# A change to a kernel

A Trainium2 kernel in raw Bass. Each change is traced through the code before it is run; then its result is given, and at the end why.

## The inputs

From the reference program:

~~~python
kernel_name = 'mk_adj_ffn_d1_adj_r2_cf4da2'
~~~

The reference program's inputs, by name, type and shape:

~~~text
x: float32 [64, 128, 128]
adj: float32 [64, 128, 128]
L0_gnn_Wq: float32 [128, 128]
L0_gnn_bq: float32 [128]
L0_gnn_Wk: float32 [128, 128]
L0_gnn_bk: float32 [128]
L0_gnn_Wv: float32 [128, 128]
L0_gnn_bv: float32 [128]
L0_gnn_Wo: float32 [128, 128]
L0_gnn_bo: float32 [128]
L0_ffn_gate_w: float32 [128, 16]
L0_ffn_gate_b: float32 [16]
L0_ffn_w1: float32 [16, 128, 256]
L0_ffn_w2: float32 [16, 128, 256]
L0_ffn_w3: float32 [16, 256, 128]
~~~

## The kernel

This version passes the check below. Parts that the changes do not touch are left out, as marked.

~~~python
from contextlib import ExitStack
import concourse.bass as bass
from concourse import mybir
F32 = mybir.dt.float32
F32R = mybir.dt.float32r
BF16 = mybir.dt.bfloat16
I32 = mybir.dt.int32
U32 = mybir.dt.uint32
ALU = mybir.AluOpType
ACT = mybir.ActivationFunctionType
AX = mybir.AxisListType
P = 128
EPS = 1e-5
NEG = -9000000000000000.0
QUAD = 4
def static(v):
    return isinstance(v, int)
def wait(eng, sem, count):
    if not static(count) or count > 0:
        eng.wait_ge(sem, count)
def graph_attention_moe(nc, x, adj, wq, bq, wk, bk, wv, bv, wo, bo, gate_w, gate_b, w1, w2, w3, out):
    G, N, D = x.shape
    E, _, HID = w1.shape
    HEADS = 8
    HD = D // HEADS
    assert N == P and D == P and HID == 2 * P and HD == 16 and G % QUAD == 0
    QSCALE = float(HD) ** -0.5
    TOKENS = G * N
    TOPK = 2
    REGION = TOKENS + P
    ROW = D + 2
    NT_MAX = TOPK * TOKENS // P + E - 1
    RING = 16
    NT = -(-NT_MAX // RING) * RING
    FILL_ROW = E * REGION
    UP, DOWN = 2 * HID, 2 * D
    CHUNK = 4
    PAIRS = 8
    LAG = 4
    TILE_LOOP = RING + LAG
    NCHUNK = G // CHUNK
    X_START, X_FIRST = 4, 12
    STATS, APPLY, XT, QKV = 5, 4, 3, 2
    T_FIRST = -STATS
    T_LOOP = 18
    T_LOOP_END = T_LOOP + (G - STATS - T_LOOP) // QUAD * QUAD
    T_LAST = G - QUAD + 9
    assert T_LOOP_END > T_LOOP
    PIECE = E * UP // 64
    SPLIT_FIRST = X_FIRST - 2
    SPLIT_STEPS = T_LOOP_END - SPLIT_FIRST + (E * UP - (T_LOOP_END - SPLIT_FIRST) * PIECE) // (2 * PIECE)
    assert E * UP == G * N and UP == 2 * DOWN and SPLIT_FIRST < T_LOOP and SPLIT_FIRST + SPLIT_STEPS < T_LAST
    assert (T_LOOP_END - SPLIT_FIRST) % 2 == 0
    xs = nc.dram_tensor("slots", (E * REGION + P, ROW), F32, kind="Internal").ap()
    ys = nc.dram_tensor("expert_rows", (TOPK * TOKENS, D), F32, kind="Internal").ap()
    with ExitStack() as ctx:
        def sb(name, shape, dt=F32):
            return ctx.enter_context(nc.sbuf_tensor(name, shape, dt))
        def sem(name):
            return ctx.enter_context(nc.semaphore(name))
        bank = [ctx.enter_context(nc.psum_tensor(f"bank{i}", [P, 512], F32)) for i in range(8)]
        score_bank, pt_bank, misc_bank = bank[0:4], bank[4:6], bank[6:8]
        with ExitStack() as first_use:
            adj_all = first_use.enter_context(nc.sbuf_tensor("adj_all", [P, G * N], F32))
            w12_sb = first_use.enter_context(nc.sbuf_tensor("w12_sb", [P, E * UP], F32))
        w12_hi, w12_lo = sb("w12_hi", [P, E * UP], F32R), sb("w12_lo", [P, E * UP], F32R)
        w3_sb = sb("w3_sb", [P, E * DOWN])
        no_edge = sb("no_edge", [P, G * N], BF16)
        x_all = sb("x_all", [P, G * D])
        wq_sb, wk_sb, wv_sb, wo_sb = (sb(n, [P, D]) for n in ("wq_sb", "wk_sb", "wv_sb", "wo_sb"))
        gw_sb = sb("gw_sb", [P, E])
        bo_bc, bv_cols, gb_bc = sb("bo_bc", [P, D]), sb("bv_cols", [P, P]), sb("gb_bc", [P, E])
        bqkv = sb("bqkv", [P, 3])
        ident, neg_ident = sb("ident", [P, P]), sb("neg_ident", [P, P], BF16)
        before_bf, ones_bf = sb("before_bf", [P, P], BF16), sb("ones_bf", [P, P], BF16)
        head_of, parity = sb("head_of", [P, HEADS]), sb("parity", [P, 2])
        bk_parity, bq_scaled = sb("bk_parity", [P, 2]), sb("bq_scaled", [P, 1])
        neg_half = sb("neg_half", [P, 2])
        expert_iota, region_base = sb("expert_iota", [P, E]), sb("region_base", [P, E])
        stats, mean_var = sb("stats", [P, 2, 6]), sb("mean_var", [P, 2, 2, 2])
        var_eps, rstd = sb("var_eps", [P, 2, 2]), sb("rstd", [P, 2, 2])
        xn, xnT = sb("xn", [P, 2, D]), sb("xnT", [P, 2, P])
        qT, q_pairs, k_parity = sb("qT", [P, 2, P]), sb("q_pairs", [P, 2, 4, P]), sb("k_parity", [P, 2, 2, P])
        v_aug = sb("v_aug", [P, 4, HEADS, HD + 1])
        neg_max = sb("neg_max", [P, 2, HEADS])
        probs, probsT = sb("probs", [P, 2, HEADS, P]), sb("probsT", [P, HEADS, P])
        recip_sum, o_norm, o_T = sb("recip_sum", [P, HEADS]), sb("o_norm", [P, D]), sb("o_T", [P, P])
        x2n, x2n_kept, x2T = sb("x2n", [P, 4, D]), sb("x2n_kept", [P, 16, D]), sb("x2T", [P, P])
        logits = sb("logits", [P, QUAD, E])
        top_val, top_idx = sb("top_val", [P, QUAD, 8]), sb("top_idx", [P, QUAD, 8], U32)
        top_f = sb("top_f", [P, QUAD * TOPK])
        onehot, chosen = sb("onehot", [P, QUAD, TOPK, E]), sb("chosen", [P, QUAD, E], BF16)
        gap, gap_exp, gap_den = sb("gap", [P, QUAD]), sb("gap_exp", [P, QUAD]), sb("gap_den", [P, QUAD])
# ... lines 94 to 114 left out
        tile_out = probs[:, :, :, :].rearrange("p b h n -> p (b h) n")
        pair_rows = w12_sb[:, 0:PAIRS * CHUNK * TOPK * D].rearrange("p (r g d) -> p r g d", r=PAIRS, g=CHUNK)
        pair_sum = x2n_kept[:, 0:2 * CHUNK, :].rearrange("p (r g) d -> p r g d", r=2)
        s = {n: sem(n) for n in (
# ... lines 119 to 131 left out
            "passed_done", "table_psum", "table_f", "table_done", "regions_filled",
            "w12_hi_done", "w12_lo_done", "tile_T_psum", "tile_T_hi_done", "tile_T_lo_done", "gemm1_psum", "silu_done",
            "hidden_done", "hT_psum", "hT_done",
            "gemm2_psum", "tile_out_done", "pair_added", "sum_done", "out_stored", "apart",
        )}
        scattered = [sem(f"scattered{u}") for u in range(QUAD)]
        tile_loaded = [sem(f"tile_loaded{u}") for u in range(RING)]
        tile_scattered = [sem(f"tile_scattered{u}") for u in range(RING)]
        pair_loaded = [sem(f"pair_loaded{u}") for u in range(PAIRS)]
        def wait_apart(eng, semaphore, count):
            if static(count) and count <= 0:
                return
            eng.wait_ge(semaphore, count)
            eng.sem_inc(s["apart"], 1)
        def cols(tensor, g, width=D):
            return tensor[:, g * width:(g + 1) * width] if static(g) else tensor[:, bass.ds(g * width, width)]
        def kept_at(g):
            return x2n_kept[:, g % 16, :] if static(g) else x2n_kept[:, bass.ds(g % 16, 1), :].squeeze(1)
        def live(g):
            return not static(g) or 0 <= g < G
        def upto(count, most=G):
            return min(count, most) if static(count) else count
        def run_steps(eng, step):
            for t in range(T_FIRST, T_LOOP):
                step(t, t % QUAD)
            with eng.Fori(T_LOOP, T_LOOP_END - QUAD + 1, QUAD) as t:
                for k in range(QUAD):
                    step(t + k, (T_LOOP + k) % QUAD)
            for t in range(T_LOOP_END, T_LAST + 1):
                step(t, t % QUAD)
        def run_tiles(eng, tile_step):
            first, last = -2, NT + 3
            start = TILE_LOOP
            end = start + (NT - 2 - start) // RING * RING
            for t in range(first, start):
                tile_step(t, t % RING)
            with eng.Fori(start, end - RING + 1, RING) as t:
                for k in range(RING):
                    tile_step(t + k, (start + k) % RING)
            for t in range(end, last):
                tile_step(t, t % RING)
        def piece_of(t):
            i = t - SPLIT_FIRST
            if not static(i):
                return bass.ds(i * PIECE, PIECE)
            late = max(t - T_LOOP_END, 0)
            first = (i + late) * PIECE
            return slice(first, first + (2 if t >= T_LOOP_END else 1) * PIECE) if 0 <= i < SPLIT_STEPS else None
        def scatters(t, k):
            if static(t) and t >= G:
                return {0: (8, (0,)), 1: (9, (1, 2, 3))}.get(k, (0, ()))
            offset, us = {2: (10, (0,)), 3: (11, (1,)), 0: (12, (2,)), 1: (13, (3,))}[k]
            if static(t) and t >= G - 2:
                us = (0, 1) if k == 2 else (2, 3)
            return offset, us
        def quad_of(t, offset):
            if static(t):
                q = (t - offset) // QUAD
                return q if 0 <= q < G // QUAD else None
            return t
        def place_of(t, offset):
            return int(quad_of(t, offset) == G // QUAD - 1) if static(t) else 0
        def quad_count(t, offset, each=1):
            if static(t):
                return each * ((t - offset) // QUAD + 1)
            return (t - (offset - QUAD)) * each // QUAD if each % QUAD else (t - (offset - QUAD)) * (each // QUAD)
        block = ctx.enter_context(nc.Block())
        @block.sync
        def _(sp):
            x_v = x.rearrange("g n d -> n g d")
            adj_v = adj.rearrange("g n m -> n g m")
            xa = x_all[:, :].rearrange("p (g d) -> p g d", d=D)
            aa = adj_all[:, :].rearrange("p (g d) -> p g d", d=N)
            sp.dma_start(xa[:, 0:X_START, :], x_v[:, 0:X_START, :]).then_inc(s["x_start_loaded"], 16)
            for dst, src in ((wq_sb, wq), (wk_sb, wk), (wv_sb, wv), (wo_sb, wo), (gw_sb, gate_w)):
                sp.dma_start(dst[:, :], src).then_inc(s["small_loaded"], 16)
            for j, src in ((0, bq), (1, bk), (2, bv)):
                sp.dma_start(bqkv[:, j:j + 1], src.rearrange("(p a) -> p a", a=1)).then_inc(s["small_loaded"], 16)
            for dst, src in ((bo_bc, bo), (gb_bc, gate_b)):
                sp.dma_start(dst[:, :], src.rearrange("(a d) -> a d", a=1).to_broadcast([P, dst.shape[1]])
                             ).then_inc(s["small_loaded"], 16)
            sp.dma_start(xa[:, X_START:X_FIRST, :], x_v[:, X_START:X_FIRST, :]).then_inc(s["x_first_loaded"], 16)
            sp.dma_start(aa[:, 0:X_FIRST, :], adj_v[:, 0:X_FIRST, :]).then_inc(s["adj_first_loaded"], 16)
            sp.dma_start(xa[:, X_FIRST:G, :], x_v[:, X_FIRST:G, :]).then_inc(s["x_rest_loaded"], 16)
            sp.dma_start(aa[:, X_FIRST:G, :], adj_v[:, X_FIRST:G, :]).then_inc(s["adj_rest_loaded"], 16)
            w12_v = w12_sb[:, :].rearrange("p (e n) -> p e n", e=E)
            sp.dma_start(w12_v[:, :, 0:HID], w1.rearrange("e d h -> d e h")).then_inc(s["experts_loaded"], 16)
            sp.dma_start(w12_v[:, :, HID:UP], w2.rearrange("e d h -> d e h")).then_inc(s["experts_loaded"], 16)
            w3_v = w3_sb[:, :].rearrange("p (e n) -> p e n", e=E)
            for c in range(2):
# ... lines 222 to 228 left out
            for e in range(E):
                first = sp.snap(behind[e], min_val=e * REGION, max_val=e * REGION + TOKENS)
                sp.dma_start(xs[bass.ds(first, P), :], fill[:, :]).then_inc(s["regions_filled"], 16)
            for u in range(QUAD):
                sp.wait_ge(scattered[u], 16 * TOPK * (G // QUAD))
            sp.wait_ge(s["regions_filled"], 16 * (E + 1))
            sp.wait_ge(s["table_done"], 2)
            def load_tile(t, u, first_lap):
                if not first_lap:
                    wait_apart(sp, tile_scattered[u], t - u)
                row = sp.value_load(row_at[0:1, bass.ds(t, 1)], min_val=0, max_val=FILL_ROW)
                sp.dma_start(tile_in[:, u, :], xs[bass.ds(row, P), :]).then_inc(tile_loaded[u], 16)
            for t in range(RING):
                load_tile(t, t, True)
# ... lines 243 to 258 left out
        def _(pool):
# ... lines 260 to 275 left out
            g_.iota(dest[:, :, :], [[TOPK * P, QUAD], [1, TOPK]], base=0, channel_multiplier=TOPK,
                    allow_small_or_imprecise_dtypes=True).then_inc(s["const_zeroed"], 1)
            pool.wait_ge(s["const_zeroed"], 1)
            g_.affine_select(out=ident[:, :], in_=ident[:, :], compare_op=ALU.not_equal, fill=1.0, base=0,
                             pattern=[[-1, P]], channel_multiplier=1)
            g_.affine_select(out=before_bf[:, :], in_=before_bf[:, :], compare_op=ALU.is_gt, fill=0.0, base=0,
                             pattern=[[1, P]], channel_multiplier=-1)
            g_.affine_select(out=not_behind[:, :], in_=not_behind[:, :], compare_op=ALU.is_ge, fill=0.0, base=0,
                             pattern=[[1, E]], channel_multiplier=-1)
            g_.iota(fill[:, D + 1:D + 2].bitcast(I32), [[1, 1]], base=TOPK * TOKENS, channel_multiplier=1)
            g_.tensor_scalar(region_base[:, :], region_base[:, :], float(P), None, ALU.mult)
            g_.affine_select(out=head_of[:, :], in_=head_of[:, :], compare_op=ALU.is_ge, fill=0.0, base=0,
                             pattern=[[-HD, HEADS]], channel_multiplier=1).then_inc(s["const_zeroed"], 1)
            pool.wait_ge(s["const_zeroed"], 2)
            g_.affine_select(out=head_of[:, :], in_=head_of[:, :], compare_op=ALU.is_ge, fill=0.0, base=HD - 1,
                             pattern=[[HD, HEADS]], channel_multiplier=-1).then_inc(s["const_made"], 1)
            def fill_half(t, offset, h):
                q, half = quad_count(t, offset), slice(2 * h, 2 * h + 2)
                made = 2 * q - 1 + h if static(q) else (t - 8) // 2
                if h == 0:
                    pool.wait_ge(s["gates_done"], q)
                    pool.wait_ge(s["slot_done"], q)
                    wait_apart(pool, s["dest_done"], quad_count(t, offset + QUAD))
                for u in range(half.start, half.stop):
                    wait_apart(pool, scattered[u], quad_count(t, offset + QUAD, 16 * TOPK))
                at = place_of(t, offset)
                g_.tensor_copy(rows[:, half, :, D], gates[:, at, half, :])
                g_.tensor_copy(rows[:, half, :, D + 1].bitcast(I32), dest[:, half, :])
                g_.tensor_copy(slot_out[:, half, :], slot[:, at, half, :]).then_inc(s["rows_made"], 1)
                wait_apart(pool, s["rows_made"], made)
                if h == 1:
                    g_.tensor_scalar(dest[:, :, :], dest[:, :, :], float(QUAD * P * TOPK), None, ALU.add
                                     ).then_inc(s["dest_done"], 1)
            def scatter_rows(t, offset, u):
                g = t - offset + u if static(t) else t + (u - offset)
                wait_apart(pool, s["row_data"], g + 1)
                for c in range(TOPK):
                    g_.indirect_dma_start(
                        out=xs, out_offset=bass.IndirectOffsetOnAxis(ap=slot_out[:, u, c:c + 1], axis=0),
                        in_=rows[:, u, c, :], in_offset=None,
                        bounds_check=FILL_ROW - 1, oob_is_err=False).then_inc(scattered[u], 16)
            def step(t, k):
                if live(t + STATS) or live(t - 2):
                    b = (k + 1) % 2
                    if live(t + STATS):
                        wait_apart(pool, s["mv1_done"], t + STATS + 1)
                    if live(t - 2):
                        wait_apart(pool, s["mv2_done"], t - 1)
                    g_.tensor_scalar(var_eps[:, b, :], mean_var[:, b, :, 1], EPS, None, ALU.add
                                     ).then_inc(s["eps_done"], 1)
                    wait_apart(pool, s["eps_done"], t - T_FIRST + 1)
                    g_.tensor_tensor(rstd[:, b, :], var_eps[:, b, :], neg_half[:, :], ALU.pow
                                     ).then_inc(s["rstd_done"], 1)
                g = t + XT
                if live(g):
                    if static(t) and g == 0:
                        pool.wait_ge(s["bias_done"], 1)
                    pool.wait_ge(s["xn_done"], g + 1)
                    g_.tensor_tensor(cols(x_all, g), cols(x_all, g), bo_bc[:, :], ALU.add).then_inc(s["x_bo_done"], 1)
                offset, us = scatters(t, k)
                if quad_of(t, offset) is not None:
                    for u in us:
                        if u % 2 == 0:
                            fill_half(t, offset, u // 2)
                        scatter_rows(t, offset, u)
            run_steps(pool, step)
            def scatter_tile(t, u):
                wait_apart(pool, s["tile_out_done"], t + 1)
                g_.indirect_dma_start(
                    out=ys, out_offset=bass.IndirectOffsetOnAxis(ap=tile_in[:, u, D + 1:D + 2].bitcast(I32), axis=0),
                    in_=tile_out[:, u, :], in_offset=None,
                    bounds_check=TOPK * TOKENS - 1, oob_is_err=False).then_inc(tile_scattered[u], 16)
            with pool.Fori(0, NT - RING + 1, RING) as t:
                for u in range(RING):
                    scatter_tile(t + u, u)
        @block.vector
        def _(dve):
            v = nc.vector
            v.memset(q_pairs[:, :, :, :], 0.0)
            dve.wait_ge(s["const_made"], 1)
            v.tensor_reduce(parity[:, :], head_of[:, :].rearrange("p (j a) -> p a j", a=2), AX.X, ALU.add
                            ).then_inc(s["parity_done"], 1)
            v.tensor_scalar(neg_ident[:, :], ident[:, :], NEG, None, ALU.mult)
            v.tensor_copy(next_free[:, :], region_base[:, :])
            def mark_absent(first, last):
                v.tensor_scalar(no_edge[:, first * N:last * N], adj_all[:, first * N:last * N], 0.0, None, ALU.is_le
                                ).then_inc(s["mask_done"], 1)
            def route_top2(t, k):
                wait_apart(dve, s["logit_done"], t - 3)
                v.max(top_val[:, k, :], logits[:, k, :]).then_inc(s["top_val_done"], 1)
                wait_apart(dve, s["top_val_done"], t - 3)
                v.max_index(top_idx[:, k, :], top_val[:, k, :], logits[:, k, :]).then_inc(s["top_idx_done"], 1)
                if k == 3:
                    if quad_of(t, 11) is not None:
                        dve.wait_ge(s["gap_exp_done"], quad_count(t, 11))
                    v.tensor_tensor(gap[:, :], top_val[:, :, 1], top_val[:, :, 0], ALU.subtract
                                    ).then_inc(s["gap_done"], 1)
            def route_onehot(t):
                dve.wait_ge(s["top_idx_done"], t - 3)
                v.tensor_copy(top_f[:, :].rearrange("p (u c) -> p u c", c=TOPK), top_idx[:, :, 0:TOPK]
                              ).then_inc(s["top_f_done"], 1)
                dve.wait_ge(s["top_f_done"], quad_count(t, 7))
                v.tensor_tensor(onehot[:, :, :, :].rearrange("p u c e -> p (u c) e"),
                                expert_iota[:, :].unsqueeze(1).to_broadcast([P, QUAD * TOPK, E]),
                                top_f[:, :].unsqueeze(2).to_broadcast([P, QUAD * TOPK, E]), ALU.is_equal
                                ).then_inc(s["onehot_done"], 1)
                dve.wait_ge(s["onehot_done"], quad_count(t, 7))
                v.tensor_tensor(chosen[:, :, :], onehot[:, :, 0, :], onehot[:, :, 1, :], ALU.add
                                ).then_inc(s["chosen_done"], 1)
            def route_places(t, misc):
                q = quad_count(t, 8)
                rank = misc[:, 256:256 + (QUAD + 1) * E].rearrange("p (u e) -> p u e", e=E)
                dve.wait_ge(s["rank_psum"], q)
                wait(dve, s["free_done"], quad_count(t, 8 + QUAD))
                v.tensor_tensor(place[:, :, :], rank[:, 0:QUAD, :],
                                next_free[:, :].unsqueeze(1).to_broadcast([P, QUAD, E]), ALU.add
                                ).then_inc(s["place_done"], 1)
                dve.wait_ge(s["place_done"], q)
                v.tensor_tensor(next_free[:, :], rank[:, QUAD, :], next_free[:, :], ALU.add).then_inc(s["free_done"], 1)
            def route_slots(t, offset):
                q = quad_count(t, offset)
                for c in range(TOPK):
                    hot = v.tensor_tensor(place_hot[:, :, c, :], onehot[:, :, c, :], place[:, :, :], ALU.mult)
                hot.then_inc(s["place_hot_done"], 1)
                dve.wait_ge(s["place_hot_done"], q)
                at = place_of(t, offset)
                if not at:
                    wait(dve, s["rows_made"], quad_count(t, offset + QUAD, 2))
                with nc.allow_low_precision(reason="whole numbers below 2^24, exact in float32 and int32"):
                    v.tensor_reduce(slot[:, at, :, :].rearrange("p u c -> p (u c)"),
                                    place_hot[:, :, :, :].rearrange("p u c e -> p (u c) e"), AX.X, ALU.add
                                    ).then_inc(s["slot_done"], 1)
            def route_gates(t, offset):
                q = quad_count(t, offset)
                at = place_of(t, offset)
                if not at:
                    wait(dve, s["rows_made"], quad_count(t, offset + QUAD, 2))
                dve.wait_ge(s["gap_exp_done"], q)
                v.tensor_scalar(gap_den[:, :], gap_exp[:, :], 1.0, None, ALU.add).then_inc(s["gap_den_done"], 1)
                dve.wait_ge(s["gap_den_done"], q)
                v.reciprocal(gates[:, at, :, 0], gap_den[:, :]).then_inc(s["gate1_done"], 1)
                dve.wait_ge(s["gate1_done"], q)
                v.tensor_tensor(gates[:, at, :, 1], gates[:, at, :, 0], gap_exp[:, :], ALU.mult).then_inc(s["gates_done"], 1)
            def split_lo(t):
                piece = piece_of(t)
                dve.wait_ge(s["w12_hi_done"], t - SPLIT_FIRST + 1)
                v.tensor_tensor(w12_lo[:, piece], w12_sb[:, piece], w12_hi[:, piece].bitcast(F32), ALU.subtract
                                ).then_inc(s["w12_lo_done"], 1)
            def step(t, k):
                m0, m1 = misc_bank[k % 2], misc_bank[(k + 1) % 2]
                if static(t) and t == -STATS:
                    dve.wait_ge(s["x_start_loaded"], 16)
                if static(t) and t == X_START - STATS:
                    dve.wait_ge(s["x_first_loaded"], 16)
                if static(t) and t == X_FIRST - STATS:
                    dve.wait_ge(s["x_rest_loaded"], 16)
                if static(t) and t == -XT:
                    dve.wait_ge(s["small_loaded"], 16 * 10)
                    dve.wait_ge(s["parity_done"], 1)
                    v.tensor_scalar(bk_parity[:, :], parity[:, :], bqkv[:, 1:2], None, ALU.mult)
                    v.tensor_copy(bv_cols[:, :], bqkv[:, 2:3].to_broadcast([P, P]))
                    v.tensor_scalar(bq_scaled[:, :], bqkv[:, 0:1], QSCALE, None, ALU.mult).then_inc(s["const_dve"], 1)
                if static(t) and t == -QKV:
                    dve.wait_ge(s["bias_psum"], 1)
                    v.tensor_tensor(bo_bc[:, :], bank[0][:, 0:D], bo_bc[:, :], ALU.add).then_inc(s["bias_done"], 1)
                if static(t) and t == X_FIRST - 2:
                    dve.wait_ge(s["adj_rest_loaded"], 16)
                    mark_absent(X_FIRST, G)
                def row_max(h):
                    dve.wait_ge(s["score_psum"], 2 * t + h + 1)
                    v.tensor_reduce(neg_max[:, k % 2, 4 * h:4 * h + 4],
                                    score_bank[2 * (k % 2) + h][:, :].rearrange("p (a n) -> p a n", a=4),
                                    AX.X, ALU.max, negate=True).then_inc(s["max_done"], 1)
                g = t - 1
                if live(g):
                    dve.wait_ge(s["pt_psum"], 2 * g + 1)
                    wait(dve, s["pv_psum"], 2 * (g - 1) + 1)
                    v.tensor_copy(probsT[:, 0:4, :], pt_bank[0][:, :].rearrange("p (h n) -> p h n", h=4)
                                  ).then_inc(s["pt0_done"], 1)
                if live(t):
                    row_max(0)
                g = t - 2
                if live(g):
                    dve.wait_ge(s["wo_psum"], g + 1)
                    dve.wait_ge(s["x_bo_done"], g + 1)
                    v.tensor_tensor(cols(x_all, g), m0[:, 0:D], cols(x_all, g), ALU.add).then_inc(s["x2_done"], 1)
                g = t + STATS
                if live(g):
# ... lines 464 to 474 left out
                    wait_apart(dve, s["stats2_done"], g + 1)
                    v.bn_aggr(mean_var[:, (k + 1) % 2, 1, :], stats[:, 1, :]).then_inc(s["mv2_done"], 1)
                g = t + APPLY
                if live(g):
                    b = (k + APPLY) % 2
                    dve.wait_ge(s["rstd_done"], t - T_FIRST)
                    wait(dve, s["xT_psum"], g - 1)
                    v.tensor_scalar(xn[:, b, :], cols(x_all, g), mean_var[:, b, 0, 0:1], rstd[:, b, 0:1],
                                    ALU.subtract, ALU.mult).then_inc(s["xn_done"], 1)
                if live(t):
                    row_max(1)
                g = t - 4
                if live(g):
                    dve.wait_ge(s["logit_psum"], g + 1)
                    wait(dve, s["x2T_psum"], upto(t - 2))
                    v.tensor_tensor(logits[:, k, :], m1[:, P:P + E], gb_bc[:, :], ALU.add).then_inc(s["logit_done"], 1)
                g = t - 3
                if live(g):
                    dve.wait_ge(s["x2T_psum"], g + 1)
                    v.tensor_copy(x2T[:, :], m1[:, 0:P]).then_inc(s["x2T_done"], 1)
                g = t + 1
                if live(g):
                    b = (k + 1) % 2
                    dve.wait_ge(s["qkv_done"], g + 1)
                    for j in range(4):
                        rows32 = slice(32 * j, 32 * j + 32)
                        spread = v.tensor_copy(q_pairs[rows32, b, j, :], qT[rows32, b, :])
                    spread.then_inc(s["q_spread"], 1)
                if static(t) and t == -1:
                    dve.wait_ge(s["adj_first_loaded"], 16)
                    mark_absent(0, X_FIRST)
                if live(t - 4):
                    route_top2(t, k)
                if k == 3 and quad_of(t, 7) is not None:
                    route_onehot(t)
                if not (static(t) and t >= G):
                    if k == 1 and quad_of(t, 9) is not None:
                        route_gates(t, 9)
                    if k == 2 and quad_of(t, 10) is not None:
                        route_slots(t, 10)
                if piece_of(t - 1) is not None:
                    split_lo(t - 1)
                if live(t - 1):
                    dve.wait_ge(s["pv_psum"], 2 * t)
                if k == 0 and quad_of(t, 8) is not None:
                    route_places(t, m0)
                g = t - 1
                if live(g):
                    o_ps = m0[:, 0:HEADS * (HD + 1)].rearrange("p (h d) -> p h d", h=HEADS)
                    v.reciprocal(recip_sum[:, :], o_ps[:, :, HD]).then_inc(s["recip_done"], 1)
                    dve.wait_ge(s["recip_done"], g + 1)
                    wait(dve, s["oT_psum"], g)
                    v.tensor_tensor(o_norm[:, :].rearrange("p (h d) -> p h d", h=HEADS), o_ps[:, :, 0:HD],
                                    recip_sum[:, :].unsqueeze(2).to_broadcast([P, HEADS, HD]), ALU.mult
                                    ).then_inc(s["o_done"], 1)
                g = t - 2
                if live(g):
                    b = (k + 1) % 2
                    dve.wait_ge(s["rstd_done"], t - T_FIRST + 1)
                    wait(dve, s["x2T_psum"], g - 3)
                    wait(dve, s["x2n_kept"], g - 3)
                    v.tensor_scalar(x2n[:, (k + 2) % 4, :], cols(x_all, g), mean_var[:, b, 1, 0:1], rstd[:, b, 1:2],
                                    ALU.subtract, ALU.mult).then_inc(s["x2n_done"], 1)
                if static(t) and t >= G and k == 0 and quad_of(t, 8) is not None:
                    route_gates(t, 8)
                    route_slots(t, 8)
            run_steps(dve, step)
            dve.wait_ge(s["free_done"], G // QUAD)
            v.tensor_copy(next_free_i[:, :], next_free[:, :]).then_inc(s["free_i_done"], 1)
            v.tensor_tensor(counts[:, :], next_free[:, :], region_base[:, :], ALU.subtract).then_inc(s["counts_done"], 1)
            dve.wait_ge(s["counts_psum"], 1)
            v.tensor_scalar(ntiles_a[:, :], misc_bank[0][0:E, 0:1], float(P - 1), None, ALU.add).then_inc(s["nt_a"], 1)
            dve.wait_ge(s["nt_a"], 1)
            v.tensor_scalar(ntiles_i[:, :], ntiles_a[:, :], P.bit_length() - 1, None, ALU.arith_shift_right
                            ).then_inc(s["nt_i"], 1)
            dve.wait_ge(s["nt_i"], 1)
            v.tensor_copy(ntiles[:, :], ntiles_i[:, :]).then_inc(s["nt_f"], 1)
            dve.wait_ge(s["nt_f"], 1)
            v.tensor_scalar(jump[:, :], ntiles[:, :], -float(P), float(REGION), ALU.mult, ALU.add
                            ).then_inc(s["jump_done"], 1)
            dve.wait_ge(s["upto_psum"], 1)
            v.tensor_copy(tiles_upto[:, :], misc_bank[1][0:E, 0:1]).then_inc(s["upto_done"], 1)
            dve.wait_ge(s["upto_done"], 1)
            v.tensor_scalar(passed[:, :], tile_iota[:, :], tiles_upto[:, :], None, ALU.is_ge
                            ).then_inc(s["passed_done"], 1)
            dve.wait_ge(s["table_psum"], 1)
            v.tensor_scalar(expert_f[:, :], misc_bank[0][0:1, 0:NT], float(E - 1), None, ALU.min)
            v.tensor_tensor(row_f[:, :], misc_bank[1][0:1, 0:NT], tile_row0[:, :], ALU.add).then_inc(s["table_f"], 1)
            dve.wait_ge(s["table_f"], 1)
            v.tensor_scalar(w_at[:, :], expert_f[:, :], float(DOWN), None, ALU.mult).then_inc(s["table_done"], 1)
            v.tensor_scalar(row_at[:, :], row_f[:, :], float(FILL_ROW), None, ALU.min).then_inc(s["table_done"], 1)
            def tile_step(t, k):
                g = t + 1
                if not static(g) or 0 <= g < NT:
                    b = (k + 1) % 2
                    dve.wait_ge(s["tile_T_hi_done"], g + 1)
                    wait(dve, s["gemm1_psum"], g - 1)
                    v.tensor_tensor(tile_T_lo[:, b, :], bank[6 + b][:, 0:P], tile_T_hi[:, b, :].bitcast(F32),
                                    ALU.subtract).then_inc(s["tile_T_lo_done"], 1)
                if not static(t) or 0 <= t < NT:
                    b = k % 2
                    dve.wait_ge(s["silu_done"], t + 1)
                    wait(dve, s["hT_psum"], t - 1)
                    v.tensor_tensor(hidden[:, b, :], silu[:, b, :], bank[b][:, HID:2 * HID], ALU.mult
                                    ).then_inc(s["hidden_done"], 1)
                g = t - 1
                if not static(g) or 0 <= g < NT:
                    b = (k + 1) % 2
                    dve.wait_ge(s["hT_psum"], g + 1)
                    wait(dve, s["gemm2_psum"], g - 1)
                    v.tensor_copy(hiddenT[:, b, :], bank[2 + b][:, 0:HID]).then_inc(s["hT_done"], 1)
# ... lines 586 to 594 left out
        def _(act):
            a = nc.scalar
            def step(t, k):
                m0, m1 = misc_bank[k % 2], misc_bank[(k + 1) % 2]
                def exps(h):
                    act.wait_ge(s["max_done"], 2 * t + h + 1)
                    wait(act, s["pt_psum"], 2 * (t - 2) + h + 1)
                    for i in range(4):
                        head = 4 * h + i
                        ex = a.activation(probs[:, k % 2, head, :], score_bank[2 * (k % 2) + h][:, i * P:(i + 1) * P],
                                          ACT.Exp, bias=neg_max[:, k % 2, head:head + 1])
                    ex.then_inc(s["exp_done"], 1)
# ... lines 607 to 627 left out
                offset, us = scatters(t, k)
                if quad_of(t, offset) is not None:
                    for u in us:
                        g = t - offset + u if static(t) else t + (u - offset)
                        act.wait_ge(s["x2n_kept"], g + 1)
                        if not static(g) or g >= QUAD:
                            act.wait_ge(scattered[u], quad_count(t, offset + QUAD, 16 * TOPK))
                        a.copy(rows[:, u, :, 0:D], kept_at(g).unsqueeze(1).to_broadcast([P, TOPK, D])
                               ).then_inc(s["row_data"], 1)
                piece = piece_of(t)
                if piece is not None:
                    if static(t) and t == SPLIT_FIRST:
                        act.wait_ge(s["experts_loaded"], 16 * 4)
                        act.wait_ge(s["mask_done"], 2)
                    a.copy(w12_hi[:, piece], w12_sb[:, piece]).then_inc(s["w12_hi_done"], 1)
                if live(t):
                    exps(1)
                if k == 0 and quad_of(t, 8) is not None:
                    q = quad_count(t, 8)
                    act.wait_ge(s["gap_done"], q)
# ... lines 648 to 650 left out
                if live(g):
                    b = (k + QKV) % 2
                    if static(t) and g == 0:
                        act.wait_ge(s["const_dve"], 1)
                    act.wait_ge(s["qkv_psum"], g + 1)
# ... lines 656 to 664 left out
            def tile_step(t, k):
                g = t + 1
                if not static(g) or 0 <= g < NT:
                    b = (k + 1) % 2
                    act.wait_ge(s["tile_T_psum"], g + 1)
                    wait(act, s["gemm1_psum"], g - 1)
                    a.copy(tile_T_hi[:, b, :], bank[6 + b][:, 0:P]).then_inc(s["tile_T_hi_done"], 1)
                if not static(t) or 0 <= t < NT:
                    b = k % 2
                    act.wait_ge(s["gemm1_psum"], t + 1)
                    wait(act, s["hidden_done"], t - 1)
                    a.activation(silu[:, b, :], bank[b][:, 0:HID], ACT.Silu).then_inc(s["silu_done"], 1)
                g = t - 3
                if not static(g) or 0 <= g < NT:
                    u = (k - 3) % RING
                    act.wait_ge(s["gemm2_psum"], g + 1)
                    if not static(g) or g >= RING:
                        act.wait_ge(tile_scattered[u], g - u)
                    a.activation(tile_out[:, u, :], bank[4 + (k + 1) % 2][:, 0:D], ACT.Copy,
                                 scale=tile_in[:, u, D:D + 1]).then_inc(s["tile_out_done"], 1)
# ... lines 685 to 688 left out
        def _(pe):
            mm, tr = nc.tensor.matmul, nc.tensor.transpose
            def step(t, k):
                m0, m1 = misc_bank[k % 2], misc_bank[(k + 1) % 2]
                def absent_edges(h):
                    wait(pe, s["exp_done"], 2 * (t - 2) + h + 1)
                    mm(score_bank[2 * (k % 2) + h][:, :].rearrange("p (a n) -> p a n", a=4), neg_ident[:, :],
                       cols(no_edge, t).unsqueeze(1).to_broadcast([P, 4, P]), start=True, stop=False)
                def scores(h):
                    at = score_bank[2 * (k % 2) + h]
                    for j in range(2):
                        last = mm(at[:, 2 * j * P:2 * (j + 1) * P], q_pairs[:, k % 2, 2 * h + j, :],
                                  k_parity[:, k % 2, :, :].rearrange("p a n -> p (a n)"), start=False, stop=(j == 1))
                    last.then_inc(s["score_psum"], 1)
                def transpose_probs(h):
                    g = t - 1
                    pe.wait_ge(s["exp_done"], 2 * g + h + 1)
                    wait(pe, s["pt1_done" if h else "pt0_done"], g)
                    for i in range(4):
                        last = tr(pt_bank[h][:, i * P:(i + 1) * P], probs[:, (k + 1) % 2, 4 * h + i, :], ident[:, :])
                    last.then_inc(s["pt_psum"], 1)
                def weigh_values(h):
                    g = t - 1
                    pe.wait_ge(s["pt1_done" if h else "pt0_done"], g + 1)
                    for head in range(4 * h, 4 * h + 4):
                        last = mm(m0[:, head * (HD + 1):(head + 1) * (HD + 1)], probsT[:, head, :],
                                  v_aug[:, (k + 3) % 4, head, :], start=True, stop=True)
                    last.then_inc(s["pv_psum"], 1)
                if live(t):
                    pe.wait_ge(s["q_spread"], t + 1)
                    if static(t):
                        pe.wait_ge(s["mask_done"], 1 if t < X_FIRST else 2)
                        pe.wait_ge(s["bias_done"], 1)
                    absent_edges(0)
# ... lines 723 to 742 left out
                if live(g):
                    if static(t) and g == 0:
                        pe.wait_ge(s["const_made"], 1)
                    pe.wait_ge(s["xn_done"], g + 1)
# ... lines 747 to 752 left out
                if live(t - 1):
                    wait(pe, s["x2_done"], t - 1)
                    pe.wait_ge(s["qkv_done"], upto(t + 2))
                    weigh_values(0)
                if k == 0 and quad_of(t, 8) is not None:
                    pe.wait_ge(s["chosen_done"], quad_count(t, 8))
                    pe.wait_ge(s["x2_done"], upto(t - 1))
# ... lines 760 to 762 left out
                    for u in range(QUAD + 1):
# ... lines 764 to 766 left out
                        for w in range(u):
                            last = mm(at, ones_bf[:, :], chosen[:, w, :], start=(u == QUAD and w == 0), stop=(w == u - 1))
                    last.then_inc(s["rank_psum"], 1)
                if live(t - 4) or live(t - 3):
# ... lines 771 to 784 left out
                if live(t - 1):
                    weigh_values(1)
                if static(t) and t == -XT:
                    pe.wait_ge(s["const_dve"], 1)
                    mm(bank[0][:, 0:D], bv_cols[:, :], wo_sb[:, :], start=True, stop=True).then_inc(s["bias_psum"], 1)
# ... lines 790 to 810 left out
            def load_columns(t):
                count = min(LAG + RING, NT - (t - LAG)) if static(t) else LAG + RING
                at = slice(t - LAG, t - LAG + count) if static(t) else bass.ds(t - LAG, count)
                pe.load(column_regs[0:count], w_at[0:1, at])
            def columns(i):
                return pe.snap(column_regs[i], min_val=0, max_val=(E - 1) * DOWN)
            def due(g):
                return not static(g) or 0 <= g < NT
            pe.wait_ge(s["w12_lo_done"], SPLIT_STEPS)
            def tile_step(t, k):
                i = (k - TILE_LOOP) % RING + LAG
                if static(t) and t < TILE_LOOP:
                    i = t
                    if t == 0:
                        load_columns(LAG)
                elif i == LAG:
                    load_columns(t)
                if due(t):
                    b = k % 2
                    col = columns(i)
                    pe.wait_ge(s["tile_T_hi_done"], t + 1)
                    wait(pe, s["hidden_done"], t - 1)
                    mm(bank[b][:, :], tile_T_hi[:, b, :], w12_hi[:, bass.ds(2 * col, UP)],
                       start=True, stop=False)
                    mm(bank[b][:, :], tile_T_hi[:, b, :], w12_lo[:, bass.ds(2 * col, UP)],
                       start=False, stop=False)
                    pe.wait_ge(s["tile_T_lo_done"], t + 1)
                    mm(bank[b][:, :], tile_T_lo[:, b, :], w12_hi[:, bass.ds(2 * col, UP)],
                       start=False, stop=True).then_inc(s["gemm1_psum"], 1)
                g = t - 3
                if due(g):
                    b, col = (k + 1) % 2, columns(i - 3)
                    pe.wait_ge(s["hT_done"], g + 1)
                    wait(pe, s["tile_out_done"], g - 1)
                    for c in range(2):
                        last = mm(bank[4 + b][:, 0:D], hiddenT[:, b, c * P:(c + 1) * P],
                                  w3_sb[:, bass.ds(col + c * D, D)], start=(c == 0), stop=(c == 1))
                    last.then_inc(s["gemm2_psum"], 1)
                g = t + 2
                if due(g):
                    b, u = k % 2, (k + 2) % RING
                    pe.wait_ge(tile_loaded[u], g + (RING - u))
                    wait(pe, s["tile_T_lo_done"], g - 1)
                    tr(bank[6 + b][:, 0:P], tile_in[:, u, 0:D], ident[:, :]).then_inc(s["tile_T_psum"], 1)
                g = t - 1
                if due(g):
                    b = (k + 1) % 2
                    pe.wait_ge(s["hidden_done"], g + 1)
                    wait(pe, s["hT_done"], g - 1)
                    for c in range(2):
                        last = tr(bank[2 + b][:, c * P:(c + 1) * P], hidden[:, b, c * P:(c + 1) * P], ident[:, :])
                    last.then_inc(s["hT_psum"], 1)
            run_tiles(pe, tile_step)
_INS = ["x", "adj", "L0_gnn_Wq", "L0_gnn_bq", "L0_gnn_Wk", "L0_gnn_bk", "L0_gnn_Wv", "L0_gnn_bv", "L0_gnn_Wo",
        "L0_gnn_bo", "L0_ffn_gate_w", "L0_ffn_gate_b", "L0_ffn_w1", "L0_ffn_w2", "L0_ffn_w3"]
def kernel(**inputs):
# ... lines 867 to 871 left out
    for name in _INS:
        a = np.ascontiguousarray(inputs[name])
        arrays[f"in_{name}"] = a
        args.append(nc.dram_tensor(f"in_{name}", a.shape, mybir.dt.from_np(a.dtype), kind="ExternalInput").ap())
    out = nc.dram_tensor("out", arrays["in_x"].shape, F32, kind="ExternalOutput").ap()
    graph_attention_moe(nc, *args, out)
    r = run_bass_kernel_spmd(nc, [arrays], core_ids=[0])
    return r.results[0]["out"]
~~~

## The check

Each version is built for the chip and then run in the instruction-level simulator with its race detector on. The run must end, and the outputs must be finite and agree with the reference within bounds. A version can fail by a data race, a semaphore race, a deadlock, NaN or inf, wrong values, a read of memory that it has not written, or a refusal by the build. The simulator fills memory that was never written with NaN and refuses most reads of bytes that still belong to an earlier tile. The race detector takes semaphore waits and drains, with what follows from them, as order. Queue order serves between TensorE's matmuls and transposes, except in the row-tile case below; on another engine it does not order a compute instruction's write after an earlier compute instruction's read, whatever the distance. It also counts as data races, when nothing orders them, two engines on one PSUM bank and 32-partition quadrant, reads included; two matmuls from different row tiles of one tiling mode into one bank and quadrant; and two Pool instructions in which different Q7 cores both read or both write the same 16 partitions, the cores being counted from each operand's start partition. A wait on an engine's compute instruction covers its earlier compute instructions. Most reads of SBUF or PSUM bytes last written under another tensor's name are refused, padding included.

## Change 1, to the kernel above

~~~diff
--- before.py
+++ after.py
@@ -46,11 +46,13 @@
     T_LOOP_END = T_LOOP + (G - STATS - T_LOOP) // QUAD * QUAD
     T_LAST = G - QUAD + 9
     assert T_LOOP_END > T_LOOP
-    PIECE = E * UP // 64
+    PIECES = 64
+    PIECE = E * UP // PIECES
     SPLIT_FIRST = X_FIRST - 2
-    SPLIT_STEPS = T_LOOP_END - SPLIT_FIRST + (E * UP - (T_LOOP_END - SPLIT_FIRST) * PIECE) // (2 * PIECE)
-    assert E * UP == G * N and UP == 2 * DOWN and SPLIT_FIRST < T_LOOP and SPLIT_FIRST + SPLIT_STEPS < T_LAST
-    assert (T_LOOP_END - SPLIT_FIRST) % 2 == 0
+    EARLY = T_LOOP - SPLIT_FIRST
+    SPLIT_STEPS = EARLY + (T_LOOP_END - T_LOOP) + (PIECES - 2 * EARLY - (T_LOOP_END - T_LOOP)) // 2
+    assert E * UP == G * N and UP == 2 * DOWN and EARLY > 0 and SPLIT_FIRST + SPLIT_STEPS < T_LAST
+    assert (T_LOOP_END - T_LOOP) % 2 == 0 and 2 * EARLY + T_LOOP_END - T_LOOP <= PIECES
     xs = nc.dram_tensor("slots", (E * REGION + P, ROW), F32, kind="Internal").ap()
     ys = nc.dram_tensor("expert_rows", (TOPK * TOKENS, D), F32, kind="Internal").ap()
     with ExitStack() as ctx:
@@ -171,12 +173,16 @@
             for t in range(end, last):
                 tile_step(t, t % RING)
         def piece_of(t):
-            i = t - SPLIT_FIRST
-            if not static(i):
-                return bass.ds(i * PIECE, PIECE)
-            late = max(t - T_LOOP_END, 0)
-            first = (i + late) * PIECE
-            return slice(first, first + (2 if t >= T_LOOP_END else 1) * PIECE) if 0 <= i < SPLIT_STEPS else None
+            if not static(t):
+                return bass.ds((t - T_LOOP + 2 * EARLY) * PIECE, PIECE)
+            if not 0 <= t - SPLIT_FIRST < SPLIT_STEPS:
+                return None
+            if t < T_LOOP:
+                first = 2 * (t - SPLIT_FIRST)
+            else:
+                first = t - T_LOOP + 2 * EARLY + max(t - T_LOOP_END, 0)
+            count = 1 if T_LOOP <= t < T_LOOP_END else 2
+            return slice(first * PIECE, (first + count) * PIECE)
         def scatters(t, k):
             if static(t) and t >= G:
                 return {0: (8, (0,)), 1: (9, (1, 2, 3))}.get(k, (0, ()))
@@ -314,6 +320,11 @@
                         out=xs, out_offset=bass.IndirectOffsetOnAxis(ap=slot_out[:, u, c:c + 1], axis=0),
                         in_=rows[:, u, c, :], in_offset=None,
                         bounds_check=FILL_ROW - 1, oob_is_err=False).then_inc(scattered[u], 16)
+            def split_lo(t):
+                piece = piece_of(t)
+                wait_apart(pool, s["w12_hi_done"], t - SPLIT_FIRST + 1)
+                g_.tensor_tensor(w12_lo[:, piece], w12_sb[:, piece], w12_hi[:, piece].bitcast(F32), ALU.subtract
+                                ).then_inc(s["w12_lo_done"], 1)
             def step(t, k):
                 if live(t + STATS) or live(t - 2):
                     b = (k + 1) % 2
@@ -338,6 +349,8 @@
                         if u % 2 == 0:
                             fill_half(t, offset, u // 2)
                         scatter_rows(t, offset, u)
+                if piece_of(t - 1) is not None:
+                    split_lo(t - 1)
             run_steps(pool, step)
             def scatter_tile(t, u):
                 wait_apart(pool, s["tile_out_done"], t + 1)
@@ -416,11 +429,6 @@
                 v.reciprocal(gates[:, at, :, 0], gap_den[:, :]).then_inc(s["gate1_done"], 1)
                 dve.wait_ge(s["gate1_done"], q)
                 v.tensor_tensor(gates[:, at, :, 1], gates[:, at, :, 0], gap_exp[:, :], ALU.mult).then_inc(s["gates_done"], 1)
-            def split_lo(t):
-                piece = piece_of(t)
-                dve.wait_ge(s["w12_hi_done"], t - SPLIT_FIRST + 1)
-                v.tensor_tensor(w12_lo[:, piece], w12_sb[:, piece], w12_hi[:, piece].bitcast(F32), ALU.subtract
-                                ).then_inc(s["w12_lo_done"], 1)
             def step(t, k):
                 m0, m1 = misc_bank[k % 2], misc_bank[(k + 1) % 2]
                 if static(t) and t == -STATS:
@@ -512,8 +520,6 @@
                         route_gates(t, 9)
                     if k == 2 and quad_of(t, 10) is not None:
                         route_slots(t, 10)
-                if piece_of(t - 1) is not None:
-                    split_lo(t - 1)
                 if live(t - 1):
                     dve.wait_ge(s["pv_psum"], 2 * t)
                 if k == 0 and quad_of(t, 8) is not None:
~~~

### Trace

1. The diff, hunk by hunk.
   - Constants: `PIECES = 64`, `EARLY = T_LOOP - SPLIT_FIRST`, and new `SPLIT_STEPS` and asserts.
   - `piece_of`: two pieces per step before `T_LOOP`, one in the loop, two from `T_LOOP_END`. It indexes `w12_hi`, `w12_lo` and `w12_sb`.
   - Pool gains `split_lo`: reads `w12_sb` and `w12_hi`, writes `w12_lo`, waits on `w12_hi_done`, increments `w12_lo_done` and, through `wait_apart`, `apart`.
   - Pool `step` calls `split_lo(t - 1)` at its end.
   - DVE loses the definition of `split_lo`.
   - DVE loses the call in `step`.

2. Sizes. `pair_rows` slices `w12_sb[:, 0:PAIRS * CHUNK * TOPK * D]`, which is 8192 columns, and UP = 512, so E is at least 16. The assert `E * UP == G * N` then gives G = 64 for E = 16. `T_LOOP_END` = 18 + (64-5-18)//4*4 = 58. PIECE = 8192/64 = 128 columns. SPLIT_FIRST = 10, EARLY = 8. `SPLIT_STEPS` = 8 + 40 + (64-16-40)//2 = 52. The asserts hold: 62 < T_LAST = 69, 40 is even, and 56 <= 64.

3. Does ACT cover every piece of `w12_hi`? ACT calls `piece_of(t)` with its own t.
   - t = 10: first 0, count 2, pieces 0 and 1.
   - t = 17: first 14, count 2, pieces 14 and 15.
   - Loop t = 18: `(t - T_LOOP + 2 * EARLY)` = 16, piece 16. Loop t = 57: piece 55.
   - t = 58: first 40+16+0 = 56, pieces 56 and 57. t = 59: 57+1 = 58. t = 61: 59+3 = 62, pieces 62 and 63.
   All 64 pieces are covered in 52 increments of `w12_hi_done`.

4. Storage of the two halves. `adj_all` and `w12_sb` are allocated inside `first_use` and released, and `w12_hi`, `w12_lo` of the same sizes are allocated next, so by the order of allocation they lie over the old pair, `w12_lo` over `w12_sb`. `act.wait_ge(s["mask_done"], 2)` guards the overwriting of `adj_all`. Pool's subtract is elementwise in place with equal offsets, after ACT's read of the same piece, since it waits on `w12_hi_done`. Those bytes came from DMAs that ACT waited for with `experts_loaded` at 64, and Pool's wait on ACT carries that order.

5. Is the Pool instruction legal? All operands are in SBUF, start at partition 0 and have fp32-sized elements, so no PSUM is touched. The cores each use their own 16 partitions. The output is F32R, as it was on DVE; the Trainium skill does not say whether GpSimd may write that dtype. A small refusal risk stays open.

6. Counts on Pool. `split_lo(t - 1)` at step t waits for (t-1)-10+1 = t-10. Step 11 waits for 1, which ACT gives at its step 10. Step 18 waits for 8, given at ACT step 17. Step 62 waits for 52, given at step 61. `w12_lo_done` rises once per Pool step 11..62, thus to 52, and `pe.wait_ge(s["w12_lo_done"], SPLIT_STEPS)` can pass.

7. Can Pool and ACT block each other? ACT's copies into `rows` wait for `scattered[u]` of an earlier quad, and Pool's added wait at step t needs only ACT step t-1. DVE at step t needs `rstd_done`, which Pool issues at the start of step t, before the new wait of that step; that Pool step follows the wait on ACT step t-2. ACT t-2 needs DVE results of t-2 and earlier. No printed line closes a circle.

8. Which columns does Pool write? Pool's argument is t-1, while whether it is static depends on the loop, not on its value. `run_steps` makes t static for -5..17 and 58..69, and a register value for 18..57.
   - Step 11: `piece_of(10)`, pieces 0 and 1.
   - Step 17, the last before the loop: `piece_of(16)`, first 12, pieces 12 and 13.
   - Step 18, first trip, k = 0: the argument is t + 0 - 1, with value 17 but not static. The branch `return bass.ds((t - T_LOOP + 2 * EARLY) * PIECE, PIECE)` gives (17-18+16) = 15, width one piece: piece 15 only.
   - Step 19: value 18, piece 16.
   - Step 57: value 56, piece 54.
   - Step 58: `piece_of(57)` static, T_LOOP <= 57 < T_LOOP_END, first 55, count 1: piece 55.
   - Step 59: `piece_of(58)`, pieces 56 and 57. Step 62: pieces 62 and 63.
   At 17 the static form says pieces 14 and 15, the register form says 15. No Pool call names piece 14. In the old form both branches gave i = t-10 with one piece, so this entry to the loop agreed.

9. Does another line write piece 14 of `w12_lo`? The DVE writer is removed, and the printed code has no other writer of `w12_lo`. Columns 14*128 = 1792 to 1919 keep the raw weights that the SP DMA wrote under the name `w12_sb`.

10. Are they read? PE does `mm(bank[b][:, :], tile_T_hi[:, b, :], w12_lo[:, bass.ds(2 * col, UP)])`, with `w_at` = expert * DOWN = expert * 256. Expert 3 gives 2*768 = 1536, range 1536..2047, which contains 1792..1919. With 8192 tokens choosing two of 16 experts, expert 3 almost surely owns a tile. The count of 52 lets PE past its wait, so nothing stops the read. The bytes were last written under `w12_sb`, so the read is refused. Unchecked, the product would carry the raw weight twice there, giving wrong values.

11. Removed DVE waits. Only `w12_hi_done` goes. Did DVE rely on it elsewhere? `row_max` overwrites `neg_max[k % 2]` after `score_psum`, whose PE chain waits for `exp_done` of t-2; `gap` is guarded by `gap_exp_done`; `xn` by `xT_psum`. The later pair phase lies behind PE work that waited on `w12_lo_done`. DVE lines 464 to 474 and 586 to 594 are left out, so those uses stay unchecked.

12. Weighing. The unwritten piece 14 at the entry of the loop is certain on every schedule once expert 3 has a tile, and it is met at that tile's second matmul, before any output. A refusal of the F32R write on Pool would come earlier but has no supporting line. The forecast is a refused read of `w12_lo` bytes that were never written under that name.

Verdict before the run: it reads memory that it has not written, or goes out of bounds (chance of passing: 3 in 100).

### Result

The version read memory that it had not written, or went out of bounds.

~~~text
RuntimeError: Attempt to read data for sbuf tensor w12_lo (id: 9) accessed memory that's potentially conflicting with
  - w12_sb (line 67, 
~~~

## Trying a fix

Step 8 found it: piece 14 of `w12_lo` (id 9) is never written, so `w12_sb` (line 67, message cut there) still owns the bytes. Pool must name each piece ACT names; calling `split_lo(t)` keeps both on the same branch at both loop edges, leaving `piece_of` unchanged.

~~~diff
--- before.py
+++ after.py
@@ -350,6 +350,6 @@
                             fill_half(t, offset, u // 2)
                         scatter_rows(t, offset, u)
-                if piece_of(t - 1) is not None:
-                    split_lo(t - 1)
+                if piece_of(t) is not None:
+                    split_lo(t)
             run_steps(pool, step)
             def scatter_tile(t, u):
~~~

Pool now subtracts pieces 14 and 15 at step 17, 16 to 55 in the loop, 56 to 63 at steps 58 to 61: all 64, with 52 increments. The new risk is the wait on ACT's same step. Pool issues `rstd_done` and its scatters before that wait, and already waits there for `row_data`, so no printed line closes a circle. Left-out ACT lines and DVE's lost order on ACT keep some doubt. Chance of passing: 83 in 100.

The patched version passed the check.

The pass confirms that, with one argument for ACT and Pool, no read of `w12_lo` meets unwritten bytes and that Pool's closer wait closes no circle in the simulator; the patched version was not run on a chip. The patch cures the fault. It gives up the one step of slack between ACT's copy and Pool's subtract, and keeps the move to Pool. Mending `piece_of` itself, so that the doubled pieces end before 17, would be another place, but not enough alone: nine pieces would remain after the loop, and the four doubled steps there cover eight, so `SPLIT_STEPS` would have to change too (not tried).

## Why change 1 failed

The rule is the code's index arithmetic: two callers of a helper with a static and a register form cover the same range if each value reaches both in the same form, or if the forms agree on every value that reaches one caller static and the other as a register. Before the change both gave one piece there, which protected the lagged call. The check adds its refusal of bytes last written under another name. By the code, a chip would be harmed too: the raw weight, added to the high part, counts about twice (not run).

The trace in hindsight. The forecast was right. Step 8 decided it by splitting the argument's value 17 from its being static; steps 9 and 10 followed the missing piece to the `w12_lo` matmul. Recounted with E = 16, steps 2, 3, 6, 8, 9 and 10 hold. Step 4's overlay rested on order of allocation; the message bears it out for `w12_lo` and `w12_sb`. Step 5's doubt about an F32R output on GpSimd is settled for the build and simulator, since the patched version keeps that instruction. The patched version also passed with a closer wait than the one in step 7: Pool's step `t` needs ACT's step `t`. Step 11 left lines 464 to 474 and 586 to 594 unchecked; the pass shows no race there in the simulator.

To carry over. When a helper's result depends on whether its argument is a constant or a loop register, and two callers pass arguments some steps apart, such as `t` and `t - 1`, evaluate both edges of the loop and check that both forms cover the same range for each value that reaches the callers in different forms. Do not take a completed semaphore count as proof that every piece was written.
